# A change to a kernel

A Trainium2 kernel in raw Bass. Each change is traced through the code before it is run; then its result is given, and at the end why.

## The inputs

The reference program's inputs, by name, type and shape:

~~~text
x: float32 [1250, 512]
src: int32 [20000]
dst: int32 [20000]
L0_gnn_W: float32 [512, 512]
L0_gnn_a: float32 [1024, 1]
L0_gnn_base_w: float32 [512, 512]
L0_gnn_spline_w: float32 [512, 512, 8]
L1_gnn_W: float32 [3, 512, 512]
L1_gnn_b: float32 [3, 512]
L1_gnn_gamma: float32 [3, 512]
L1_gnn_beta: float32 [3, 512]
~~~

## The kernel

This version passes the check below. Parts that the changes do not touch are left out, as marked.

~~~python
from contextlib import ExitStack
import concourse.bass as bass
from concourse import mybir
F32 = mybir.dt.float32
F32R = mybir.dt.float32r
F16 = mybir.dt.float16
I32 = mybir.dt.int32
ALU = mybir.AluOpType
ACT = mybir.ActivationFunctionType
AX = mybir.AxisListType.X
P = 128
N = 1250
D = 512
E = 20000
LAYERS = 3
NT = -(-N // P)
NP = NT * P
DC = D // P
NG = 3
G = 418
NGP = NG * G
TAIL = N - (NT - 1) * P
LASTG = N - (NG - 1) * G
HALF = NP // 2
HB = HALF // 2
SUB = P // 2
STEPS = NP // SUB
WIN = 10
CHUNKS = 160
WINDOWS = CHUNKS // WIN
EP = CHUNKS * P
NO_NODE = 4096
ROWS = 125
ROWLEN = E // ROWS
SPL = 8
KB = SPL + 1
BLK = DC * D
INV_STEP = 2.5
LEAK = 0.2
EPS = 1e-5
PAIR = 2
# ... lines 42 to 47 stand in the diff
    with ExitStack() as ctx:
        def sem(name):
            return ctx.enter_context(nc.semaphore(name))
        base = 16512
        used = {}
        def at(name, col, shape, dt):
            size = 1
            for s in shape:
                size *= s
            size = size * (2 if dt == F16 else 4)
            used[name] = (col, col + -(-size // 4))
            return nc.alloc_sbuf_tensor_at(name, [P, *shape], dt, offset=base + 4 * col)
        Z1, Z2, Z3, Z4, Z5 = 0, 12800, 31232, 36352, 50432
        CT = at("CT", Z1, [NT, NP], F16)
        C16 = at("C16", Z1 + 6400, [NT, NP], F16)
# ... lines 63 to 65 left out
        CF = at("CF", Z1, [NT, NP], F32R)
        WKf = at("WKf", Z2, [KB, BLK], F32)
        WKh = at("WKh", Z2, [KB, 2, BLK], F16)
        XH = at("XH", Z2, [DC, NP], F32R)
        XL = at("XL", Z2 + 5120, [DC, NP], F32R)
        GWf = at("GWf", Z2 + 10240, [DC, D], F32)
        GWH = at("GWH", Z2 + 12288, [DC, D], F32R)
        GWL = at("GWL", Z2 + 14336, [DC, D], F32R)
# ... lines 74 to 80 stand in the diff
        hL = at("hL", Z4 + 2560, [NT, D], F16)
        OS = at("OS", Z4 + 5120, [2, WIN, HALF], F16)
        AL = at("AL", Z4 + 5120, [NT, NP], F16)
        U = at("U", Z4 + 5120, [NP], F32)
# ... lines 85 to 96 stand in the diff
        YH = at("YH", Z4, [NT, D], F32R)
        YL = at("YL", Z4 + 5120, [NT, D], F32R)
        ZT = at("ZT", Z4 + 10240, [2, NGP], F32)
        z5 = [Z5]
        def small(name, shape, dt=F32):
            h = at(name, z5[0], shape, dt)
            z5[0] = -(-used[name][1] // 8) * 8
            return h
        ident = small("ident", [P])
        ones = small("ones", [P])
        ident16 = small("ident16", [P], F16)
        ones16 = small("ones16", [P], F16)
# ... lines 109 to 123 stand in the diff
        tmin = small("tmin", [2])
        wss = small("wss", [KB])
        wsc = small("wsc", [4])
# ... lines 127 to 131 left out
        dvb_at = z5[0]
        dvb = small("dvb", [NP])
# ... lines 134 to 136 left out
        rowi = at("rowi", dvb_at + 320, [ROWLEN + 1], I32)
        rowf = at("rowf", dvb_at + 488, [ROWLEN + 1], F32)
# ... lines 139 to 144 stand in the diff
        JH = at("JH", Z4 + 5120, [2 * NT, D], F16)
        dsti2 = at("dsti2", Z4, [CHUNKS], I32)
# ... lines 147 to 155 stand in the diff
        consts2_set = sem("consts2_set")
        edges_in = sem("edges_in")
        x_in = sem("x_in")
        att_in = sem("att_in")
        wk_in = sem("wk_in")
        xT_in = sem("xT_in")
        gw_in = sem("gw_in")
        gpar_in = sem("gpar_in")
# ... lines 164 to 169 stand in the diff
        sub_counted = sem("sub_counted")
        sub_copied = sem("sub_copied")
        tposed = sem("tposed")
        tposed_out = sem("tposed_out")
# ... lines 174 to 180 stand in the diff
        norm_set = sem("norm_set")
        ln_std = sem("ln_std")
# ... lines 183 to 186 left out
        wa_set = sem("wa_set")
        ln_rows = sem("ln_rows")
        h_rows = sem("h_rows")
        h_high = sem("h_high")
# ... lines 191 to 197 left out
        exps = sem("exps")
        att_f32 = sem("att_f32")
        att_high = sem("att_high")
        att_low = sem("att_low")
# ... lines 202 to 208 left out
        wk_scaled = sem("wk_scaled")
        wk_high = sem("wk_high")
        wk_low = sem("wk_low")
        k_abs = sem("k_abs")
        k_clip = sem("k_clip")
        k_sq = sem("k_sq")
        k_cubea = sem("k_cubea")
        k_cubeb = sem("k_cubeb")
        k_val = sem("k_val")
        k_silu = sem("k_silu")
        k_high = sem("k_high")
        k_low = sem("k_low")
        k_used = sem("k_used")
        kan_copied = sem("kan_copied")
        x1_out = sem("x1_out")
        ln_sum = sem("ln_sum")
        ln_dev = sem("ln_dev")
# ... lines 226 to 230 left out
        c9_set = sem("c9_set")
        cf_copied = sem("cf_copied")
        cf_set = sem("cf_set")
        xpads_zero = sem("xpads_zero")
        gw_high = sem("gw_high")
# ... lines 236 to 238 left out
        y_low = sem("y_low")
        z_done = sem("z_done")
        z_out = sem("z_out")
# ... lines 242 to 283 left out
        def _(pool):
            nc.gpsimd.memset(hx[:, NT - 1, :], 0.0).then_inc(pads_set, 1)
# ... lines 286 to 293 left out
            for t in range(NT):
                pool.wait_ge(h_high, t + 1)
# ... lines 296 to 305 stand in the diff
                for u in range(SUNITS):
                    pool.wait_ge(k_sq, g * SUNITS + (u + 1))
                    nc.gpsimd.tensor_tensor(kd[:, u % 2, :], kd[:, u % 2, :], kb[:, u % 2, :], ALU.mult
                                            ).then_inc(k_cubeb, 1)
            pool.wait_ge(k_used, NG * UNITS + RING)
# ... lines 311 to 337 stand in the diff
        def _(act):
            act.wait_ge(wa_spread, 1)
            nc.scalar.copy(WAB[:, :, :], bank[:, 4:6, :]).then_inc(wa_set, 1)
            def copy_sub(t, half, n):
# ... lines 342 to 377 stand in the diff
            nc.scalar.activation(wsc[:, 2:3], bank[:, 7, 0:1], ACT.Sqrt, bias=tiny[:, 0:1]).then_inc(norm_set, 1)
            act.wait_ge(pq_spread, 1)
            nc.scalar.copy(PQ[:, 0, :], bank[:, 0:3, :].rearrange("p b c -> p (b c)")[:, 0:NP])
            nc.scalar.copy(PQ[:, 1, :], bank[:, 3:6, :].rearrange("p b c -> p (b c)")[:, 0:NP]).then_inc(pq_set, 1)
# ... lines 382 to 405 stand in the diff
                    act.wait_ge(agg_out, NG * DC)
                    src = AGG[:, PAIR * (u % 2):PAIR * (u % 2) + PAIR, bass.ds(g * G, G)]
                    nc.scalar.activation(kv[:, u % 2, :].rearrange("p (c n) -> p c n", c=PAIR), src, ACT.Abs,
# ... lines 409 to 438 stand in the diff
                if g >= 2:
                    act.wait_ge(ln_y, g - 1)
                nc.scalar.activation(rst[:, g % 2, :], bank[:, 6 + g % 2, 0:G], ACT.Sqrt, bias=tiny[:, 1:2],
                                     scale=1.0 / D).then_inc(ln_std, 1)
# ... lines 443 to 446 left out
            for g in range(NG):
                act.wait_ge(ln_dev, g + 1)
# ... lines 449 to 463 stand in the diff
                    act.wait_ge(bn_set, l * DC + (c + 1))
                    nc.scalar.activation(Z[:, c, :], Z[:, c, :], ACT.Relu, bias=bnc[:, 1, c:c + 1],
                                         scale=bnc[:, 0, c:c + 1]).then_inc(relu_set, 1)
# ... lines 467 to 475 stand in the diff
            def each(ap, n):
                return bass.AP(ap.tensor, ap.offset, [ap.ap[0], [0, n], ap.ap[1]])
            def wide(ap, m):
                return bass.AP(ap.tensor, ap.offset, [ap.ap[0], ap.ap[1], [0, m]])
            def diagonals(out, cols, done):
                n = out.shape[1]
                V.tensor_tensor(out, each(ident[:, :], n), wide(cols, P), ALU.mult).then_inc(done, 1)
            V.memset(ones[:, :], 1.0)
# ... lines 484 to 490 stand in the diff
            V.memset(tiny[:, 1:2], EPS)
# ... lines 492 to 498 stand in the diff
            V.tensor_copy(srcm[:, :], srci[:, :])
            V.tensor_scalar(dsti2[:, :], dsti[:, :], 6, 6, ALU.arith_shift_right, ALU.arith_shift_left)
# ... lines 501 to 515 left out
            ins.then_inc(counts_done, 1)
# ... lines 517 to 541 left out
            V.tensor_reduce(tot[0:1, 3, 0:1], tot[0:1, 2, 0:STEPS + 1], AX, ALU.add)
            dve.drain()
# ... lines 544 to 593 stand in the diff
                    V.tensor_tensor_reduce(out=JH[:, 2 * t + k, :], in0=hx[:, t, :], in1=WAB[:, k, :], scale=1.0, scalar=0.0,
# ... lines 595 to 597 left out
            dve.wait_ge(squares, KB)
            V.tensor_reduce(wsc[:, 0:1], wss[:, :], AX, ALU.add).then_inc(sumsq_set, 1)
# ... lines 600 to 607 left out
            V.tensor_scalar(U[:, :], trow, tmin[:, 1:2], None, ALU.subtract).then_inc(t_used, 1)
# ... lines 609 to 632 left out
            dve.drain()
# ... lines 634 to 642 stand in the diff
                dve.wait_ge(agg_unit, u + 1)
# ... lines 644 to 646 left out
                V.reciprocal(RDN[:, :], RDN[:, :]).then_inc(rden_set, 1)
# ... lines 648 to 652 left out
            V.reciprocal(dvc[:, :], dvc[:, :])
# ... lines 654 to 684 stand in the diff
                for c in range(DC):
# ... lines 686 to 691 stand in the diff
                    ins = V.scalar_tensor_tensor(AGG[:, c, g * G:(g + 1) * G], bank[:, 4 + g % 2, 0:G], -1.0 / D,
                                                 XT[:, c, g * G:(g + 1) * G], ALU.mult, ALU.add)
                ins.then_inc(ln_dev, 1)
            def normalized(g):
# ... lines 696 to 701 left out
                ins.then_inc(ln_y, 1)
# ... lines 703 to 725 left out
            def layer(l, last):
                for t in range(NT):
                    dve.wait_ge(y_high, l * NT + (t + 1))
                    V.scalar_tensor_tensor(YL[:, t, :], bank[:, t % YB, :], dvc[:, t:t + 1], YH[:, t, :].bitcast(F32),
                                           ALU.mult, ALU.subtract).then_inc(y_low, 1)
                for c in range(DC):
                    for g in range(NG):
                        u = c * NG + g
                        dve.wait_ge(z_done, l * (DC * NG) + (u + 1))
                        V.tensor_tensor(Z[:, c, g * G:(g + 1) * G], bank[:, YB + u % YB, 0:G],
                                        dvb[:, g * G:(g + 1) * G], ALU.mult).then_inc(z_out, 1)
                    dve.drain()
                    for g in range(NG):
                        V.bn_stats(bnz[:, g, :], Z[:, c, g * G:min((g + 1) * G, N)])
                    dve.drain()
                    V.bn_aggr(bnm[:, :], bnz[:, :, :]).then_inc(bn_var, 1)
                    if c >= 1:
                        finish(l, c - 1, last)
                    dve.wait_ge(bn_std, l * DC + (c + 1))
                    b, gamma, beta = (gpar[:, k, bass.ds(l, 1), c] for k in range(3))
                    V.reciprocal(bnc[:, 2, c:c + 1], bnc[:, 2, c:c + 1])
                    V.tensor_tensor(bnc[:, 3, c:c + 1], bnm[:, 0:1], b, ALU.add)
                    dve.drain()
                    V.tensor_tensor(bnc[:, 0, c:c + 1], bnc[:, 2, c:c + 1], gamma, ALU.mult)
                    V.tensor_tensor(bnc[:, 3, c:c + 1], b, bnc[:, 3, c:c + 1], ALU.subtract)
                    dve.drain()
                    V.scalar_tensor_tensor(bnc[:, 1, c:c + 1], bnc[:, 3, c:c + 1], bnc[:, 0, c:c + 1], beta,
                                           ALU.mult, ALU.add).then_inc(bn_set, 1)
                finish(l, DC - 1, last)
# ... lines 755 to 758 left out
        def _(pe):
# ... lines 760 to 762 left out
            mm(bank[0:1, 0, 0:STEPS + 2], ones[:, 0:1], cnt[:, :], start=True, stop=True).then_inc(totals_done, 1)
            def spread(b0, dg, n, done=None):
                for i in range(n):
                    ins = mm(bank[:, b0 + i // 4, (i % 4) * P:(i % 4 + 1) * P], ones[:, :], dg[:, i, :],
                             start=True, stop=True)
                if done is not None:
                    ins.then_inc(done, 1)
# ... lines 770 to 772 left out
            def count(half, buf, n, ready, used, start, stop):
                for k in range(WIN):
# ... lines 775 to 781 stand in the diff
            with pe.If(bad > 0):
                with pe.Fori(0, NT) as t:
                    for half in range(2):
                        pe.wait_ge(sub_copied, t * 2 + (half + 1))
# ... lines 786 to 793 left out
                        ins.then_inc(sub_counted, 1)
                pe.nop()
            with pe.Else():
                with pe.Fori(0, NT) as t:
                    for half in range(2):
                        pe.wait_ge(sub_copied, t * 2 + (half + 1))
# ... lines 800 to 840 left out
            for j in range(NT):
                pe.wait_ge(att_low, j + 1)
# ... lines 843 to 854 left out
                        attend(g, k, j)
# ... lines 856 to 865 stand in the diff
                        for q in range(PAIR):
# ... lines 867 to 869 left out
                            for i, (lhs, rhs) in enumerate(((wh, bh), (wh, bl), (wl, bh))):
                                ins = mm(bank[:, o, 0:G], lhs, rhs, start=(u == 0 and q == 0 and i == 0),
                                         stop=(u == UNITS - 1 and q == PAIR - 1 and i == 2))
                    ins.then_inc(k_used, 1)
            def sums(b, src, done):
                for c in range(DC):
                    ins = mm(bank[:, b, 0:G], ones[:, :], src(c), start=(c == 0), stop=(c == DC - 1))
                ins.then_inc(done, 1)
            def means(g):
                if g >= 2:
                    pe.wait_ge(ln_dev, g - 1)
# ... lines 881 to 894 left out
            def layer(l):
                pe.wait_ge(gw_low, l + 1)
                for t in range(NT):
                    pe.wait_ge(y_low, l * NT + (t + 1))
                    for c in range(DC):
                        xh, xl = (X[:, c, t * P:(t + 1) * P] for X in (XH, XL))
                        for i, (lhs, rhs) in enumerate(((xh, GWH), (xh, GWL), (xl, GWH))):
                            ins = mm(bank[:, t % YB, :], lhs, rhs[:, c, :], start=(c == 0 and i == 0),
                                     stop=(c == DC - 1 and i == 2))
                    ins.then_inc(y_done, 1)
                pe.wait_ge(y_low, l * NT + (NT + YB))
                pe.wait_ge(cf_set, NT)
                for o in range(DC):
                    for g in range(NG):
                        u = o * NG + g
                        pe.wait_ge(z_out, l * (DC * NG) + (u + 1))
                        for j in range(NT):
                            for i, Y in enumerate((YH, YL)):
                                ins = mm(bank[:, YB + u % YB, 0:G], Y[:, j, o * P:(o + 1) * P],
                                         CF[:, j, g * G:(g + 1) * G], start=(j == 0 and i == 0),
                                         stop=(j == NT - 1 and i == 1))
                        ins.then_inc(z_done, 1)
# ... lines 917 to 926 left out
    src = np.pad(i["src"], (0, EP - E))
    dst = np.pad(i["dst"], (0, EP - E), constant_values=NO_NODE)
# ... lines 929 to 949 left out
~~~

## The check

Each version is built for the chip and then run in the instruction-level simulator with its race detector on. The run must end, and the outputs must be finite and agree with the reference within bounds. A version can fail by a data race, a semaphore race, a deadlock, NaN or inf, wrong values, a read of memory that it has not written, or a refusal by the build. The simulator fills memory that was never written with NaN and refuses most reads of bytes that still belong to an earlier tile. The race detector takes semaphore waits and drains, with what follows from them, as order. Queue order serves between TensorE's matmuls and transposes, except in the row-tile case below; on another engine it does not order a compute instruction's write after an earlier compute instruction's read, whatever the distance. It also counts as data races, when nothing orders them, two engines on one PSUM bank and 32-partition quadrant, reads included; two matmuls from different row tiles of one tiling mode into one bank and quadrant; and two Pool instructions in which different Q7 cores both read or both write the same 16 partitions, the cores being counted from each operand's start partition. A wait on an engine's compute instruction covers its earlier compute instructions. Most reads of SBUF or PSUM bytes last written under another tensor's name are refused, padding included.

## Change 1, to the kernel above

~~~diff
--- before.py
+++ after.py
@@ -42,6 +42,7 @@
 UNITS = KB * DC // PAIR
 SUNITS = SPL * DC // PAIR
 RING = 6
+AHEAD = 4
 YB = 4
 def build(nc, x, xT, src_c, dst_c, dst_flat, W, a, wk, gwT, gvec, outT):
     x1_dram = nc.dram_tensor("x1_scratch", (D, N), F32, kind="Internal").ap()
@@ -74,7 +75,7 @@
         C9 = at("C9", Z2 + 16384, [NP], F16)
         XR = at("XR", Z2, [DC, NGP], F32)
         hx = at("hx", Z3, [NT, D], F32)
-        EX = at("EX", Z3, [2, 2, NP], F32)
+        EX = at("EX", Z3, [4, NP], F32)
         AGG = at("AGG", Z3, [DC, NGP], F32)
         Z = at("Z", Z3, [DC, NGP], F32)
         hH = at("hH", Z4, [NT, D], F16)
@@ -85,12 +86,14 @@
         SCR = at("SCR", Z4 + 6400, [NP], F32)
         MSK = at("MSK", Z4 + 7680, [2, NP], F16)
         DG = at("DG", Z4 + 8960, [2, NT, P], F32)
-        OD = at("OD", Z4 + 11520, [2, WIN, P], F16)
+        OD = at("OD", Z4 + 11520, [2, P, WIN], F16)
         WAB = at("WAB", Z4 + 12800, [2, D], F32)
         PQ = at("PQ", Z4 + 11520, [2, NP], F32)
-        WS = at("WS", Z4 + 11520, [BLK], F32)
+        WS = at("WS", Z4 + 11520, [2, BLK // 2], F32)
         UC = PAIR * G
-        kv, ka, kb, kc, kd = (at(f"k{n}", Z4 + i * 2 * UC, [2, UC], F32) for i, n in enumerate("vabcd"))
+        kv, ka, kb, kc01, kd = (at(f"k{n}", Z4 + i * 2 * UC, [2, UC], F32) for i, n in enumerate("vabcd"))
+        kc2 = at("kc2", Z1 + DC * NGP, [UC], F32)
+        kc = [kc01[:, 0, :], kc01[:, 1, :], kc2[:, :]]
         BHL = at("BHL", Z4 + 10 * UC, [RING, 2, PAIR, G], F16)
         sq2 = at("sq2", Z4, [2, DC, G], F32)
         rst = at("rst", Z4 + 2 * DC * G, [2, G], F32)
@@ -109,15 +112,15 @@
         iota = small("iota", [HALF], F16)
         key = small("key", [CHUNKS])
         srcm = small("srcm", [CHUNKS])
-        kwin = small("kwin", [2, WIN])
+        kwin = small("kwin", [2, WIN], F16)
         swin = small("swin", [2, WIN])
-        koff = small("koff", [2])
+        koff = small("koff", [STEPS + 1])
         cnt = small("cnt", [STEPS + 2])
         ctl = small("ctl", [STEPS + 4], I32)
         wacol = small("wacol", [2 * DC])
         cen = small("cen", [SPL])
         tiny = small("tiny", [2])
-        mv = small("mv", [NT, 2])
+        mv = small("mv", [3, NT])
         lnr = small("lnr", [2, NT])
         st = small("st", [2, NT])
         mx = small("mx", [6, NT])
@@ -139,6 +142,8 @@
         dstf = at("dstf", dvb_at + 656, [CHUNKS], F32)
         tmp = at("tmp", dvb_at + 816, [CHUNKS], F32)
         zero16 = at("zero16", dvb_at + 976, [HB], F16)
+        iotaw = at("iotaw", dvb_at, [P, WIN], F16)
+        WS3 = at("WS3", dvb_at, [BLK // 2], F32)
         junk = at("junk", Z4 + 13824, [CHUNKS], F32)
         JC = at("JC", Z4 + 5120, [STEPS, CHUNKS], F32)
         JW = at("JW", Z4 + 2560, [2 * DC, D], F16)
@@ -147,9 +152,10 @@
         rowd = at("rowd", Z4 + 160, [ROWLEN], F32)
         DVD = at("DVD", Z4 + 5120, [NT, P], F32)
         tot = at("tot", Z4 + 320, [4, STEPS + 2], F32)
-        bns = at("bns", Z4 + 13992, [NT, 6], F32)
         RDN = at("RDN", Z4 + 13568, [G], F32)
         bank = ctx.enter_context(nc.psum_tensor("bank", [P, 8, 512], F32))
+        WSR = [WS[:, 0, :], WS[:, 1, :], WS3[:, :]]
+        EX2 = [bank[:, 5:8, :].rearrange("p b c -> p (b c)")[:, 0:NP], dvb[:, :]]
         bank16 = bank[:, :, :].rearrange("p b c -> p (b c)").bitcast(F16).rearrange("p (b c) -> p b c", b=8)
         pads_set = sem("pads_set")
         consts_set = sem("consts_set")
@@ -164,6 +170,9 @@
         counts_done = sem("counts_done")
         totals_done = sem("totals_done")
         ctl_set = sem("ctl_set")
+        iota_wide = sem("iota_wide")
+        window_set = sem("window_set")
+        g_window_set = sem("g_window_set")
         onehots = sem("onehots")
         g_onehots = sem("g_onehots")
         g_onehots_used = sem("g_onehots_used")
@@ -174,7 +183,6 @@
         squares = sem("squares")
         degs_done = sem("degs_done")
         degs_out = sem("degs_out")
-        ln_rowvar = sem("ln_rowvar")
         ln_rowstd = sem("ln_rowstd")
         dv_diag = sem("dv_diag")
         dv_spread = sem("dv_spread")
@@ -296,10 +304,13 @@
                 nc.gpsimd.tensor_tensor(hL[:, t, :], hx[:, t, :], hH[:, t, :], ALU.subtract).then_inc(h_low, 1)
             for j in range(NT):
                 pool.wait_ge(att_high, j + 1)
-                nc.gpsimd.tensor_tensor(AL[:, j, :], EX[:, j % 2, 0, :], CT[:, j, :], ALU.subtract).then_inc(att_low, 1)
-            for i in range(KB):
-                pool.wait_ge(wk_high, i + 1)
-                nc.gpsimd.tensor_tensor(WKh[:, i, 1, :], WS[:, :], WKh[:, i, 0, :], ALU.subtract).then_inc(wk_low, 1)
+                nc.gpsimd.tensor_tensor(AL[:, j, :], EX[:, j % 4, :], CT[:, j, :], ALU.subtract).then_inc(att_low, 1)
+            for n in range(2 * KB):
+                pool.wait_ge(wk_scaled, 2 * (n // 2) + 2)
+                pool.wait_ge(wk_high, n + 1)
+                part = slice(n % 2 * (BLK // 2), (n % 2 + 1) * (BLK // 2))
+                nc.gpsimd.tensor_tensor(WKh[:, n // 2, 1, part], WSR[n % 3], WKh[:, n // 2, 0, part], ALU.subtract
+                                        ).then_inc(wk_low, 1)
             pool.wait_ge(agg_unit, (DC + 1) * NG)
             nc.gpsimd.memset(XT[:, :, N:NGP], 0.0).then_inc(xpad_set, 1)
             with pool.Fori(0, NG) as g:
@@ -311,27 +322,15 @@
             nc.gpsimd.memset(XH[:, :, NGP:NP].bitcast(F32), 0.0).then_inc(xpads_zero, 1)
             nc.gpsimd.memset(XL[:, :, NGP:NP].bitcast(F32), 0.0).then_inc(xpads_zero, 1)
             def split_weights(l):
-                nc.gpsimd.tensor_copy(GWH[:, :, :], GWf[:, :, :]).then_inc(gw_high, 1)
                 pool.wait_ge(gw_high, l + 1)
                 nc.gpsimd.tensor_tensor(GWL[:, :, :], GWf[:, :, :], GWH[:, :, :].bitcast(F32), ALU.subtract
                                         ).then_inc(gw_low, 1)
-            pool.wait_ge(gw_in, 16)
             split_weights(0)
-            nc.gpsimd.tensor_copy(C9[:, :], C16[:, NT - 1, :]).then_inc(c9_set, 1)
-            pool.wait_ge(c9_set, 1)
-            pool.wait_ge(x1_out, 16)
-            pool.wait_ge(ln_dev, NG)
-            for t in range(NT):
-                if t >= NT // 2:
-                    pool.wait_ge(cf_copied, t)
-                src = C9[:, :] if t == NT - 1 else C16[:, t, :]
-                nc.gpsimd.tensor_copy(CF[:, t, :], src).then_inc(cf_copied, 1)
             for t in range(NT):
                 pool.wait_ge(cf_copied, t + 1)
                 d = CF[:, t, t * P:(t + 1) * P]
                 nc.gpsimd.tensor_tensor(d, d.bitcast(F32), ident[:, :], ALU.add).then_inc(cf_set, 1)
             for l in range(1, LAYERS):
-                pool.wait_ge(gw_in, 16 * (l + 1))
                 pool.wait_ge(y_done, NT * l)
                 split_weights(l)
         @block.scalar
@@ -342,36 +341,50 @@
                 act.wait_ge(sub_counted, n + 2)
                 for s in range(2):
                     src = bank[s * SUB:(s + 1) * SUB, 2 * half:2 * half + 2, 0:HB]
-                    dst = CT[half * SUB:(half + 1) * SUB, bass.ds(t, 1), s * HALF:(s + 1) * HALF]
+                    dst = CT[half * SUB:(half + 1) * SUB, t:t + 1, s * HALF:(s + 1) * HALF]
                     ins = nc.scalar.copy(dst.rearrange("p a (b c) -> p (a b) c", b=2), src)
                 ins.then_inc(sub_copied, 1)
-            with act.Fori(0, KB) as t:
+            def statistics(t):
+                act.wait_ge(x_in, 32)
+                act.wait_ge(wa_set, 1)
+                for i in range(2):
+                    nc.scalar.activation(bank[:, 4 + i, :], hx[:, t + i, :], ACT.Identity, accum_out=mv[:, 0, t + i:t + i + 1])
+                act.drain()
+                nc.scalar.mul(mv[:, 1, t:t + 2], mv[:, 0, t:t + 2], -1.0 / D)
+                act.drain()
+                for i in range(2):
+                    nc.scalar.activation(bank[:, 4 + i, :], hx[:, t + i, :], ACT.Square, bias=mv[:, 1, t + i:t + i + 1],
+                                         accum_out=mv[:, 2, t + i:t + i + 1])
+                act.drain()
+            def activations(t):
+                act.wait_ge(ln_rows, 1)
+                for i in (t, t + 1):
+                    nc.scalar.activation(hx[:, i, :], hx[:, i, :], ACT.Relu, bias=lnr[:, 1, i:i + 1],
+                                         scale=lnr[:, 0, i:i + 1]).then_inc(h_rows, 1)
+                for i in (t, t + 1):
+                    act.wait_ge(h_rows, i + 1)
+                    nc.scalar.copy(hH[:, i, :], hx[:, i, :]).then_inc(h_high, 1)
+            for t in range(NT):
+                if t < NT // 2:
+                    statistics(2 * t)
+                else:
+                    activations(2 * t - NT)
                 for half in range(2):
                     copy_sub(t, half, 2 * t + (half + 1))
-                act.drain()
-                act.wait_ge(wk_in, 16 * t + 16)
-                act.wait_ge(wa_set, 1)
-                nc.scalar.activation(bank[:, 4:8, :].rearrange("p b c -> p (b c)"),
-                                     WKf[:, bass.ds(t, 1), :].rearrange("p a b -> p (a b)"), ACT.Square,
-                                     accum_out=wss[:, bass.ds(t, 1)]).then_inc(squares, 1)
-            for half in range(2):
-                copy_sub(NT - 1, half, 2 * (NT - 1) + half + 1)
+                if t == NT // 2 - 1:
+                    nc.scalar.activation(lnr[:, 0, :], mv[:, 2, :], ACT.Sqrt, bias=tiny[:, 1:2], scale=1.0 / D
+                                         ).then_inc(ln_rowstd, 1)
+                if t < KB:
+                    act.wait_ge(wk_in, 16 * (t + 1))
+                    nc.scalar.activation(bank[:, 4:8, :].rearrange("p b c -> p (b c)"), WKf[:, t, :], ACT.Square,
+                                         accum_out=wss[:, t:t + 1]).then_inc(squares, 1)
+                    act.wait_ge(squares, t + 1)
             for t in range(NT):
                 for b in range(2):
                     act.wait_ge(tposed, 2 * t + b + 1)
                     nc.scalar.copy(C16[:, 5 * b:5 * b + 5, t * P:(t + 1) * P],
                                    bank16[:, 2 * (t % 2) + b, 0:5 * P].rearrange("p (s c) -> p s c", s=5)
                                    ).then_inc(tposed_out, 1)
-                if t == 4:
-                    act.wait_ge(ln_rowvar, 1)
-                    nc.scalar.activation(lnr[:, 0, :], lnr[:, 0, :], ACT.Sqrt).then_inc(ln_rowstd, 1)
-            act.wait_ge(ln_rows, 1)
-            for t in range(NT):
-                nc.scalar.activation(hx[:, t, :], hx[:, t, :], ACT.Relu, bias=lnr[:, 1, t:t + 1],
-                                     scale=lnr[:, 0, t:t + 1]).then_inc(h_rows, 1)
-            for t in range(NT):
-                act.wait_ge(h_rows, t + 1)
-                nc.scalar.copy(hH[:, t, :], hx[:, t, :]).then_inc(h_high, 1)
             act.wait_ge(degs_done, 1)
             nc.scalar.activation(dvc[:, :], bank[:, 0, 0:NT], ACT.Sqrt, bias=1.0).then_inc(degs_out, 1)
             act.wait_ge(sumsq_done, 1)
@@ -382,24 +395,30 @@
             act.wait_ge(pq_set, 1)
             act.wait_ge(h_low, NT)
             def exponentials(j):
+                if j >= 4:
+                    act.wait_ge(att_low, j - 3)
                 if j >= 2:
-                    act.wait_ge(att_low, j - 1)
-                for k in range(2):
-                    ins = nc.scalar.activation(EX[:, j % 2, k, :], PQ[:, k, :], ACT.Exp, bias=mx[:, 4 + k, j:j + 1])
-                ins.then_inc(exps, 1)
+                    act.wait_ge(att_f32, j - 1)
+                nc.scalar.activation(EX[:, j % 4, :], PQ[:, 0, :], ACT.Exp, bias=mx[:, 4, j:j + 1])
+                nc.scalar.activation(EX2[j % 2], PQ[:, 1, :], ACT.Exp, bias=mx[:, 5, j:j + 1]).then_inc(exps, 1)
             exponentials(0)
             for j in range(NT):
                 if j + 1 < NT:
                     exponentials(j + 1)
                 act.wait_ge(att_f32, j + 1)
-                nc.scalar.copy(CT[:, j, :], EX[:, j % 2, 0, :]).then_inc(att_high, 1)
+                nc.scalar.copy(CT[:, j, :], EX[:, j % 4, :]).then_inc(att_high, 1)
             act.wait_ge(wscale_set, 1)
+            act.wait_ge(att_f32, NT)
             for i in range(KB):
-                if i > 0:
-                    act.wait_ge(wk_low, i)
-                nc.scalar.mul(WS[:, :], WKf[:, i, :], wsc[:, 0:1]).then_inc(wk_scaled, 1)
-                act.wait_ge(wk_scaled, i + 1)
-                nc.scalar.copy(WKh[:, i, 0, :], WS[:, :]).then_inc(wk_high, 1)
+                for n in (2 * i, 2 * i + 1):
+                    if n >= 3:
+                        act.wait_ge(wk_low, n - 2)
+                    part = slice(n % 2 * (BLK // 2), (n % 2 + 1) * (BLK // 2))
+                    nc.scalar.mul(WSR[n % 3], WKf[:, i, part], wsc[:, 0:1]).then_inc(wk_scaled, 1)
+                for n in (2 * i, 2 * i + 1):
+                    act.wait_ge(wk_scaled, n + 1)
+                    part = slice(n % 2 * (BLK // 2), (n % 2 + 1) * (BLK // 2))
+                    nc.scalar.copy(WKh[:, i, 0, part], WSR[n % 3]).then_inc(wk_high, 1)
             act.wait_ge(agg_out, NG * DC)
             with act.Fori(0, NG) as g:
                 def distance(u):
@@ -409,30 +428,29 @@
                                          bias=cen[:, u // 2:u // 2 + 1], scale=INV_STEP).then_inc(k_abs, 1)
                 def high(u):
                     act.wait_ge(k_used, g * UNITS + (u + 1))
-                    nc.scalar.copy(BHL[:, u % RING, 0, :, :], kc[:, u % 2, :].rearrange("p (c n) -> p c n", c=PAIR)
+                    nc.scalar.copy(BHL[:, u % RING, 0, :, :], kc[u % 3].rearrange("p (c n) -> p c n", c=PAIR)
                                    ).then_inc(k_high, 1)
                 distance(0)
                 for u in range(SUNITS):
                     if u + 1 < SUNITS:
                         distance(u + 1)
+                    if u >= 2:
+                        act.wait_ge(k_val, g * SUNITS + (u - 1))
+                        high(u - 2)
                     act.wait_ge(k_clip, g * SUNITS + (u + 1))
                     act.wait_ge(k_low, g * UNITS + (u + 1))
-                    nc.scalar.activation(kc[:, u % 2, :], ka[:, u % 2, :], ACT.Square, scale=(1.0 / 6.0) ** 0.5)
+                    nc.scalar.activation(kc[u % 3], ka[:, u % 2, :], ACT.Square, scale=(1.0 / 6.0) ** 0.5)
                     nc.scalar.activation(kd[:, u % 2, :], kb[:, u % 2, :], ACT.Square, scale=(4.0 / 6.0) ** 0.5
                                          ).then_inc(k_sq, 1)
-                    if u >= 1:
-                        act.wait_ge(k_val, g * SUNITS + u)
-                        high(u - 1)
-                act.wait_ge(k_low, g * UNITS + (SUNITS + 1))
-                act.wait_ge(k_val, g * SUNITS + SUNITS)
-                high(SUNITS - 1)
                 for u in range(SUNITS, UNITS):
+                    act.wait_ge(k_low, g * UNITS + (u + 1))
+                    act.wait_ge(k_val, g * SUNITS + (u - 1))
+                    high(u - 2)
                     src = AGG[:, PAIR * (u % 2):PAIR * (u % 2) + PAIR, bass.ds(g * G, G)]
-                    nc.scalar.activation(kc[:, u % 2, :].rearrange("p (c n) -> p c n", c=PAIR), src, ACT.Silu
+                    nc.scalar.activation(kc[u % 3].rearrange("p (c n) -> p c n", c=PAIR), src, ACT.Silu
                                          ).then_inc(k_silu, 1)
+                for u in range(SUNITS, UNITS):
                     act.wait_ge(k_silu, g * (UNITS - SUNITS) + (u - SUNITS + 1))
-                    if u + 1 < UNITS:
-                        act.wait_ge(k_low, g * UNITS + (u + 2))
                     high(u)
             def deviation(g):
                 act.wait_ge(ln_var, g + 1)
@@ -449,15 +467,33 @@
                 if g >= 2:
                     act.wait_ge(ln_var, g - 1)
                 nc.scalar.activation(sq2[:, g % 2, :, :], AGG[:, :, g * G:(g + 1) * G], ACT.Square).then_inc(ln_sqr, 1)
+                if g == 0:
+                    nc.scalar.copy(C9[:, :], C16[:, NT - 1, :]).then_inc(c9_set, 1)
+                if g == 1:
+                    act.wait_ge(gw_in, 16)
+                    nc.scalar.copy(GWH[:, :, :], GWf[:, :, :]).then_inc(gw_high, 1)
                 if g >= 1:
                     deviation(g - 1)
                     high_part(g - 1)
             deviation(NG - 1)
             high_part(NG - 1)
-            def layer(l, last):
+            def widen(t):
+                act.wait_ge(c9_set, 1)
+                act.wait_ge(x1_out, 16)
+                act.wait_ge(ln_dev, NG)
+                if t >= NT // 2:
+                    act.wait_ge(cf_copied, t)
+                src = C9[:, :] if t == NT - 1 else C16[:, t, :]
+                nc.scalar.copy(CF[:, t, :], src).then_inc(cf_copied, 1)
+            def layer(l, first, last):
                 for t in range(NT):
+                    if first:
+                        widen(t)
                     act.wait_ge(y_done, l * NT + (t + 1))
                     nc.scalar.mul(YH[:, t, :], bank[:, t % YB, :], dvc[:, t:t + 1]).then_inc(y_high, 1)
+                if not last:
+                    act.wait_ge(gw_in, l * 16 + 32)
+                    nc.scalar.copy(GWH[:, :, :], GWf[:, :, :]).then_inc(gw_high, 1)
                 for c in range(DC):
                     act.wait_ge(bn_var, l * DC + (c + 1))
                     nc.scalar.activation(bnc[:, 2, c:c + 1], bnm[:, 1:2], ACT.Sqrt, bias=tiny[:, 1:2]).then_inc(bn_std, 1)
@@ -467,9 +503,10 @@
                     if not last:
                         act.wait_ge(relu_set, l * DC + (c + 1))
                         nc.scalar.copy(XH[:, c, 0:NGP], Z[:, c, :]).then_inc(x_high, 1)
-            with act.Fori(0, LAYERS - 1) as l:
-                layer(l, False)
-            layer(LAYERS - 1, True)
+            layer(0, True, False)
+            with act.Fori(1, LAYERS - 1) as l:
+                layer(l, False, False)
+            layer(LAYERS - 1, False, True)
         @block.vector
         def _(dve):
             V = nc.vector
@@ -484,7 +521,6 @@
             V.memset(ones16[:, :], 1.0)
             V.memset(zero16[:, :], 0.0)
             V.memset(cnt[:, :], 0.0)
-            V.memset(koff[:, :], 0.0)
             for p in range(SPL):
                 V.memset(cen[:, p:p + 1], 0.5 * SPL - 0.5 - p)
             V.memset(tiny[:, 0:1], 1e-30)
@@ -492,7 +528,7 @@
             dve.drain()
             V.memset(wsc[:, :], 0.0).then_inc(consts2_set, 1)
             for i, (free, n) in enumerate(((sub_counted, 2), (g_onehots_used, 2), (sub_copied, 2), (k_used, RING),
-                                           (k_low, 2), (kan_copied, 1), (y_low, YB), (z_out, YB))):
+                                           (k_low, 3), (kan_copied, 1), (y_low, YB), (z_out, YB))):
                 V.memset(junk[:, i:i + 1], 0.0).then_inc(free, n)
             dve.wait_ge(edges_in, 48)
             V.tensor_copy(dstf[:, :], dsti[:, :])
@@ -544,50 +580,62 @@
             V.tensor_copy(ctl[0:1, STEPS:STEPS + 1], tot[0:1, 3, 0:1]).then_inc(ctl_set, 1)
             dve.wait_ge(ctl_set, 1)
             dve.wait_ge(wa_spread, 1)
-            def window(first, half, buf, ready):
-                V.tensor_scalar(kwin[:, buf, :], key[:, bass.ds(first, WIN)], koff[:, 0:1], None, ALU.subtract)
-                V.tensor_copy(swin[:, buf, :], srcm[:, bass.ds(first, WIN)])
+            V.tensor_scalar(koff[:, :], iota[:, 0:STEPS + 1], float(P), None, ALU.mult)
+            V.tensor_copy(iotaw[:, :, :], wide(iota[:, 0:P], WIN)).then_inc(iota_wide, 1)
+            dve.wait_ge(iota_wide, 1)
+            def extract(first, step, buf, done):
+                V.tensor_scalar(kwin[:, buf, :], key[:, bass.ds(first, WIN)], koff[:, bass.ds(step, 1)], None,
+                                ALU.subtract)
+                V.tensor_copy(swin[:, buf, :], srcm[:, bass.ds(first, WIN)]).then_inc(done, 1)
+            def destination_rows(buf):
+                V.tensor_tensor(OD[:, buf, :, :], iotaw[:, :, :], each(kwin[:, buf, :], P), ALU.is_equal)
+            def source_rows(buf, k0, k1, ready):
+                for k in range(k0, k1):
+                    ins = V.tensor_scalar(OS[:, buf, k, :], iota[:, :], swin[:, buf, k:k + 1], None, ALU.is_equal)
+                ins.then_inc(ready, 1)
+            def row_scales():
+                dve.wait_ge(ln_rowstd, 1)
+                V.reciprocal(lnr[:, 0, :], lnr[:, 0, :])
                 dve.drain()
-                for k in range(WIN):
-                    V.tensor_scalar(OD[:, buf, k, :], iota[:, 0:P], kwin[:, buf, k:k + 1], None, ALU.is_equal)
-                    ins = V.tensor_scalar(OS[:, buf, k, :], iota[:, :], swin[:, buf, k:k + 1], None, ALU.is_equal)
-                    if k % (WIN // 2) == WIN // 2 - 1:
-                        ins.then_inc(ready, 1)
-            def next_step():
-                V.tensor_scalar(koff[:, 0:1], koff[:, 0:1], float(P), None, ALU.add)
-                dve.drain()
+                V.tensor_tensor(lnr[:, 1, :], mv[:, 1, :], lnr[:, 0, :], ALU.mult).then_inc(ln_rows, 1)
             bad = dve.value_load(ctl[0:1, STEPS:STEPS + 1], min_val=0, max_val=1 << 20)
             with dve.If(bad > 0):
-                with dve.Fori(0, NT) as t:
-                    for half in range(2):
-                        with dve.Fori(0, WINDOWS // 2) as w:
-                            for buf in range(2):
-                                n = ((t * 2 + half) * (WINDOWS // 2) + w) * 2 + buf
-                                dve.wait_ge(g_onehots_used, n + 1)
-                                window(w * (2 * WIN) + buf * WIN, half, buf, g_onehots)
-                        next_step()
+                def every_window(d):
+                    with dve.Fori(0, WINDOWS // 2) as w:
+                        for buf in range(2):
+                            n = (d * (WINDOWS // 2) + w) * 2 + buf
+                            dve.wait_ge(g_onehots_used, n + 1)
+                            extract(w * (2 * WIN) + buf * WIN, d, buf, g_window_set)
+                            dve.wait_ge(g_window_set, n + 1)
+                            destination_rows(buf)
+                            source_rows(buf, 0, WIN // 2, g_onehots)
+                            source_rows(buf, WIN // 2, WIN, g_onehots)
+                with dve.Fori(0, STEPS // 2) as d:
+                    every_window(d)
+                row_scales()
+                with dve.Fori(STEPS // 2, STEPS) as d:
+                    every_window(d)
                 dve.nop()
             with dve.Else():
-                with dve.Fori(0, NT) as t:
+                extract(dve.value_load(ctl[0:1, 0:1], min_val=0, max_val=CHUNKS - WIN), 0, 0, window_set)
+                def one_window(t):
                     for half in range(2):
                         dve.wait_ge(sub_counted, t * 2 + (half + 1))
-                        first = dve.value_load(ctl[0:1, bass.ds(t * 2 + half, 1)], min_val=0, max_val=CHUNKS - WIN)
-                        window(first, half, half, onehots)
-                        next_step()
+                        dve.wait_ge(window_set, t * 2 + (half + 1))
+                        destination_rows(half)
+                        source_rows(half, 0, WIN // 2, onehots)
+                        first = dve.value_load(ctl[0:1, bass.ds(t * 2 + (half + 1), 1)], min_val=0, max_val=CHUNKS - WIN)
+                        dve.drain()
+                        extract(first, t * 2 + (half + 1), 1 - half, window_set)
+                        source_rows(half, WIN // 2, WIN, onehots)
+                with dve.Fori(0, NT // 2) as t:
+                    one_window(t)
+                row_scales()
+                with dve.Fori(NT // 2, NT) as t:
+                    one_window(t)
                 dve.nop()
-            dve.wait_ge(x_in, 32)
-            for t in range(NT):
-                V.bn_stats(bns[:, t, :], hx[:, t, :])
-            dve.drain()
-            for t in range(NT):
-                V.bn_aggr(mv[:, t, :], bns[:, t, :])
-            dve.drain()
-            V.tensor_scalar(lnr[:, 0, :], mv[:, :, 1], EPS, None, ALU.add).then_inc(ln_rowvar, 1)
-            dve.wait_ge(ln_rowstd, 1)
-            V.reciprocal(lnr[:, 0, :], lnr[:, 0, :])
-            dve.drain()
-            V.scalar_tensor_tensor(lnr[:, 1, :], mv[:, :, 0], -1.0, lnr[:, 0, :], ALU.mult, ALU.mult).then_inc(ln_rows, 1)
             dve.wait_ge(wa_set, 1)
+            dve.wait_ge(sub_counted, STEPS + 2)
             for t in range(NT):
                 dve.wait_ge(h_rows, t + 1)
                 for k in range(2):
@@ -634,9 +682,9 @@
             V.reciprocal(wsc[:, 1:2], wsc[:, 0:1]).then_inc(wscale_set, 1)
             for j in range(NT):
                 dve.wait_ge(exps, j + 1)
-                V.tensor_tensor(EX[:, j % 2, 0, :], EX[:, j % 2, 0, :], EX[:, j % 2, 1, :], ALU.max)
+                V.tensor_tensor(EX[:, j % 4, :], EX[:, j % 4, :], EX2[j % 2], ALU.max)
                 dve.drain()
-                V.scalar_tensor_tensor(EX[:, j % 2, 0, :], EX[:, j % 2, 0, :], 1.0, CT[:, j, :], ALU.min, ALU.mult
+                V.scalar_tensor_tensor(EX[:, j % 4, :], EX[:, j % 4, :], 1.0, CT[:, j, :], ALU.min, ALU.mult
                                        ).then_inc(att_f32, 1)
             for g in range(NG):
                 u = (DC + 1) * g
@@ -654,31 +702,37 @@
             dve.drain()
             diagonals(DG[:, 0, :, :], dvc[:, :], dv_diag)
             dve.wait_ge(dv_spread, 1)
+            dve.wait_ge(wk_low, 2 * KB)
             V.tensor_copy(dvb[:, :], bank[:, 5:8, :].rearrange("p b c -> p (b c)")[:, 0:NP])
             dve.wait_ge(agg_unit, (DC + 1) * NG)
-            with dve.Fori(0, NG) as g:
-                def low(u):
-                    dve.wait_ge(k_high, g * UNITS + (u + 1))
-                    V.tensor_tensor(BHL[:, u % RING, 1, :, :].rearrange("p c n -> p (c n)"), kc[:, u % 2, :],
-                                    BHL[:, u % RING, 0, :, :].rearrange("p c n -> p (c n)"), ALU.subtract).then_inc(k_low, 1)
-                for u in range(SUNITS + 1):
-                    if u >= 2:
-                        low(u - 2)
-                    if u >= 1:
-                        v = (u - 1) % 2
-                        dve.wait_ge(k_sq, g * SUNITS + u)
-                        V.tensor_tensor(kc[:, v, :], kc[:, v, :], ka[:, v, :], ALU.mult).then_inc(k_cubea, 1)
-                    if u < SUNITS:
-                        dve.wait_ge(k_abs, g * SUNITS + (u + 1))
-                        V.tensor_scalar(ka[:, u % 2, :], kv[:, u % 2, :], 2.0, 2.0, ALU.min, ALU.subtract)
-                        V.tensor_scalar(kb[:, u % 2, :], kv[:, u % 2, :], 1.0, 1.0, ALU.min, ALU.subtract
-                                        ).then_inc(k_clip, 1)
-                    if u >= 1:
-                        dve.wait_ge(k_cubea, g * SUNITS + u)
-                        dve.wait_ge(k_cubeb, g * SUNITS + u)
-                        V.tensor_tensor(kc[:, v, :], kd[:, v, :], kc[:, v, :], ALU.subtract).then_inc(k_val, 1)
+            def low(g, u):
+                dve.wait_ge(k_high, g * UNITS + (u + 1))
+                V.tensor_tensor(BHL[:, u % RING, 1, :, :].rearrange("p c n -> p (c n)"), kc[u % 3],
+                                BHL[:, u % RING, 0, :, :].rearrange("p c n -> p (c n)"), ALU.subtract).then_inc(k_low, 1)
+            def turn(g, u):
+                v = (u - 1) % 2
+                if u < SUNITS:
+                    dve.wait_ge(k_abs, g * SUNITS + (u + 1))
+                    V.tensor_scalar(ka[:, u % 2, :], kv[:, u % 2, :], 2.0, 2.0, ALU.min, ALU.subtract)
+                    V.tensor_scalar(kb[:, u % 2, :], kv[:, u % 2, :], 1.0, 1.0, ALU.min, ALU.subtract
+                                    ).then_inc(k_clip, 1)
+                if u >= 1:
+                    dve.wait_ge(k_sq, g * SUNITS + u)
+                    V.tensor_tensor(kc[(u - 1) % 3], kc[(u - 1) % 3], ka[:, v, :], ALU.mult).then_inc(k_cubea, 1)
+                if u >= 2:
+                    low(g, u - 2)
+                if u >= 1:
+                    dve.wait_ge(k_cubea, g * SUNITS + u)
+                    dve.wait_ge(k_cubeb, g * SUNITS + u)
+                    V.tensor_tensor(kc[(u - 1) % 3], kd[:, v, :], kc[(u - 1) % 3], ALU.subtract).then_inc(k_val, 1)
+            def group(g, last):
+                for u in range(AHEAD, SUNITS + 1):
+                    turn(g, u)
                 for u in range(SUNITS - 1, UNITS):
-                    low(u)
+                    low(g, u)
+                if not last:
+                    for u in range(AHEAD):
+                        turn(g + 1, u)
                 dve.wait_ge(k_used, g * UNITS + (UNITS + RING))
                 dve.wait_ge(xT_in, 16)
                 dve.wait_ge(xpad_set, 1)
@@ -686,6 +740,11 @@
                     xc = XT[:, c, bass.ds(g * G, G)]
                     ins = V.scalar_tensor_tensor(xc, bank[:, c, 0:G], wsc[:, 1:2], xc, ALU.mult, ALU.add)
                 ins.then_inc(kan_copied, 1)
+            for u in range(AHEAD):
+                turn(0, u)
+            with dve.Fori(0, NG - 1) as g:
+                group(g, False)
+            group(NG - 1, True)
             def centered(g):
                 dve.wait_ge(ln_sum, g + 1)
                 for c in range(DC):
@@ -775,7 +834,7 @@
                     if k % (WIN // 2) == 0:
                         pe.wait_ge(ready, n * 2 + (k // (WIN // 2) + 1))
                     for b in range(2):
-                        ins = mm(bank[:, 2 * half + b, 0:HB], OD[:, buf, k, :], OS[:, buf, k, b * HB:(b + 1) * HB],
+                        ins = mm(bank[:, 2 * half + b, 0:HB], OD[:, buf, :, k], OS[:, buf, k, b * HB:(b + 1) * HB],
                                  start=(start and k == 0), stop=(stop and k == WIN - 1))
                 return ins.then_inc(used, 1)
             bad = pe.value_load(ctl[0:1, STEPS:STEPS + 1], min_val=0, max_val=1 << 20)
@@ -856,10 +915,10 @@
             pe.wait_ge(agg_out, DC * NG)
             pe.wait_ge(dv_diag, 1)
             spread(5, DG[:, 0, :, :], NT, dv_spread)
-            pe.wait_ge(wk_low, KB)
+            pe.wait_ge(wk_low, 2 * KB)
             with pe.Fori(0, NG) as g:
                 for u in range(UNITS):
-                    pe.wait_ge(k_low, g * UNITS + (u + 3))
+                    pe.wait_ge(k_low, g * UNITS + (u + 4))
                     if u == 0:
                         pe.wait_ge(kan_copied, g + 1)
                     for o in range(DC):
~~~

### Trace

1. The hunks in order.
- AHEAD=4 is added. EX becomes [4,NP], OD becomes [2,P,WIN], WS becomes two halves, and WS3 is laid in dvb.
- kc becomes three slots, with kc2 at Z1+5016. kwin becomes F16, koff 21 columns and mv [3,NT].
- iotaw is laid in dvb, bns goes, and EX2 is banks 5-7 plus dvb.
- Semaphores iota_wide, window_set and g_window_set are new; ln_rowvar goes.
- Pool: AL reads EX j%4, WKh is split in halves, and the GWH, C9 and CF copies leave.
- ACT: its loop is unrolled with statistics, activations and squares; exponentials, WK, high, C9, GWH and widen change.
- DVE: koff table, extract ahead of use, row_scales, EX reads, a wk_low wait, turn/group.
- PE: OD[:, buf, :, k], wk_low 2*KB, k_low offset 4.

2. Space. In words, kwin goes from 24 to 16, koff from 8 to 24 and mv from 24 to 32: 16 words more, 64 bytes. Some small tensors are left out, so the total cannot be formed. The other new tensors lie inside old regions: iotaw takes 640 and WS3 1024 of dvb's 1280, and WS ends at Z4+13568, where RDN begins.

3. Does iotaw cover live data? It spans dvb_at to +640, over rowi and rowf and whatever the left-out lines place there; zero16 at +976 is clear of it. The write follows `dve.wait_ge(ctl_set, 1)`, an increment of DVE itself that covers its earlier reads. Readers wait on iota_wide, which also covers koff.

4. One-hot values. kwin holds key minus 128*step in F16. Integers 0..127 are exact, and rounding above 2048 cannot fall into 0..127. `each(kwin[:, buf, :], P)` gives [0,128],[1,10], matching OD's [128,10]. PE's stationary operand then has step 10, inside the column-step range that the Trainium skill's TensorE page gives for fast weight load.

5. The Else windows. extract(step 0) makes window_set 1. At t=0, half=0, the wait is 1; destination_rows(0) runs, then drain, then extract(step 1, buf 1). At half=1 the wait is 2. The drain stands between source_rows' earlier reads of swin[1-half] and the rewrite. At t=9, half=1, the index is 20: koff has 21 columns and ctl[20] is the bad count, 0 in this branch, so first=0 is in range. OD reuse at step n waits sub_counted n+1 with 2 preset, so step n-2 is finished. The If branch orders reuse by g_onehots_used n+1 and its own g_window_set.

6. Can row_scales lock up? DVE reaches it after step 9. ACT at t=4 needs sub_counted up to 12, that is ten counts, all fed by DVE already; then Sqrt increments ln_rowstd. activations(0) comes at t=5 and waits ln_rows, which DVE gives before window 10. No cycle.

7. Statistics. Identity sums land in mv[0]; after a drain mv[1] = -mean; after another, Square with that bias sums into mv[2]. Sqrt(mv[2]/D + EPS) follows a drain, and lnr[1] = mv[1]*lnr[0]: the same normalization as before. Banks 4 and 5 are rewritten after drains, and banks 4:8 by squares after a drain; `act.wait_ge(squares, t + 1)` precedes the next statistics. Printed counting uses banks 0-3. WAB's read of banks 4,5 is closed by wa_set.

8. hH is now written during counting. Bytes Z4..2560 held dsti2, rowd and tot, and JW lies under hL. DVE used those before ctl_set or wa_spread, and ACT starts after ln_rows, so the order holds. JH lies over OS, which PE reads; the new `dve.wait_ge(sub_counted, STEPS + 2)` closes that.

9. Attention. exponentials(j) writes EX[j%4] after att_low j-3, so Pool has finished tile j-4, and Pool had waited att_high, so ACT's own read is finished too. EX2[j%2] waits att_f32 j-1, so DVE's max on tile j-2 is complete. The max has one PSUM operand for even j and none for odd, legal by the Trainium skill's PSUM page.

10. Does PE touch banks 5-7 while ACT writes EX2[0]? The attend lines that pick banks are left out. Five units per group would fit banks 0-4 for the streamed pass; what comes after att_low NT is ordered after all exponentials. `spread(5, ...)` follows agg_out. ACT's earlier read of banks 3:6 closes with pq_set. Nothing printed shows a collision; this stays an open risk.

11. WK halves. For i=0, muls n=0,1 fill slots 0,1. Copies write words 0..511 and 512..1023 of the unit, both inside what mul 0 read. Pool waits wk_scaled 2 before writing words 1024 up, which mul 1 read. At i=1, n=3 needs wk_low 1; at i=2, n=5 needs wk_low 3, and Pool's item 2 needs wk_scaled 4 and wk_high 3, given at i=1. The last item n=17 makes wk_low 18 = 2*KB, matching PE. WS over PQ and WS3 over dvb are both closed by att_f32 NT; DVE's later dvb write waits wk_low 18.

12. KAN, middle unit u=8. ACT: distance(9) rewrites kv[1] after k_clip 8. high(6) waits k_val 7. Square into kc[2] waits k_low 9, less 3 preset = lows 0..5, and unit 5 was the last user of slot 2. kd[0] was read for unit 6's value, closed by k_val 7. DVE turn 8 writes ka[0] after turn 7's waits on k_sq 7, k_cubea 7 and k_cubeb 7. low(6) needs high(6), whose k_val came in turn 7. Nothing is circular.

13. Ends. At u=16 ACT needs k_low 17, lows 0..13, given by turn 15, and k_val 15; at u=17 k_low 18 and k_val 16, given by turn 16. DVE then does low 15, 16 and 17. Since 18 is a multiple of 3, slots line up across groups: new unit 0 needs low 15. turn(g+1,3) needs high(1), with k_used at most 18(g+1)+2 less 6, met by group g alone. PE's group g+1 waits kan_copied, so banks 0-3 are not restarted before evacuation. PE's k_low u+4 with preset 3 means low(u) is done.

14. kc2 spans Z1+5016..5852, over CT rows 7-9. Its first write, unit 2, follows agg_out NG*DC, so the attention matmuls are finished. XT's placement is left out; its size of 5016 words fits below kc2. CF later overwrites these bytes after ln_dev NG, which follows DVE's last low.

15. C9 and GWH on ACT cover WKh bytes. They follow ln_dev, which follows DVE's k_used wait for all units. Pool's GWL waits gw_high, which carries gw_in. For l=0 the next copy waits gw_in 32 after all y_done of that layer, so PE has finished with GWH. The sync lines that issue the loads are left out.

16. widen: CF row 5 covers C16 rows 0,1 and waits cf_copied 5; row 9 covers C16 rows 8 and 9, and its source is C9. x1_out and ln_dev stand before the first write. Pool adds the diagonal after cf_copied, and PE waits cf_set NT.

17. Weighing. No printed line gives a fault. The riskiest new access is EX2[0] in banks 5-7: DVE against ACT is closed by `act.wait_ge(att_f32, j - 1)`, while the PE side rests on left-out lines. If a failure comes, a bank conflict there is the likeliest first; the forecast is a pass.

Verdict before the run: it passes the check (chance of passing: 73 in 100).

### Result

The version passed the check.

## Why change 1 passed

A near version failed with a data race:

~~~text
RaceCondition: Single-core race (core 0)
WRITE(JH_130) without proper synchronization with prior op READ(OS_70) which is PE instruction #370, but this WRITE is only synchronized with PE instructions through #369.
Prior Instruction I-2654 :  PE Matmult wait:S[onehots]>=R[PE_tmp_2651] out=[dt.float32@bank_set:[[4096, 128], [1, 320]]] in=[dt.float16@OS_70_set:[[12800, 128], [1, 320]], dt.float16@OD_76_set:[[2560, 128], [10, 128]]] start_tensor_calc=True stop_tensor_calc=False tile_size=(128, 128) tile_position=(0, 0) 
[cut]
~~~

From that version to this one (the hunks that bear on the fault; 12 others are left out):

~~~diff
--- before.py
+++ after.py
@@ -624,4 +636,5 @@
                 dve.nop()
             dve.wait_ge(wa_set, 1)
+            dve.wait_ge(sub_counted, STEPS + 2)
             for t in range(NT):
                 dve.wait_ge(h_rows, t + 1)
~~~

JH takes 5120 words from `Z4 + 5120`; OS takes 6400 words from the same start, and PE reads OS in every counting window. The tightest place is therefore the first JH write after counting.

DVE's last window waits `sub_counted` at 20, of which 2 are preset, so it proves 18 finished steps out of 20. `dve.wait_ge(h_rows, t + 1)` adds no more: `activations(8)` at t=9 stands before `copy_sub(9, ...)`, so even the last `h_rows` follows only the wait for 20. The old kernel issued `h_rows` after all copies and transposes, which ordered JH there.

The new `dve.wait_ge(sub_counted, STEPS + 2)` waits for 22, all 20 steps. The near version lacks that line, and the message names just this pair: WRITE(JH_130) against PE instruction #370 reading OS_70, synchronized only through #369. With `start_tensor_calc=True`, #370 is likely the first matmul of the second-last step.

The deciding rule comes from the check: a write after another engine's read needs a wait, or what follows from one. The Trainium skill's overview likewise calls unsynchronized engines on the same memory a real hazard. The near version on a chip was not run.

The trace in hindsight. The forecast was right. Step 8 decided it: "JH lies over OS, which PE reads", closed by the wait on `STEPS + 2`; it did not count the 18 steps that are ordered without it. 

Step 10 rested on the left-out attend lines, and its "would fit banks 0-4" was a guess. Step 17 ranked that place above JH; the pass settles the open bank doubt for the checker. Step 11 left out that WS3, 1024 words, also overlaps `zero16` at +976, whose readers are not printed; the run raised nothing there.

To carry over. When a producer is moved earlier on its engine, recount what its semaphore still proves for a later write into reused bytes: here `h_rows` no longer came after the last two counting steps, so the JH write needed its own wait on PE.
